# A change to a kernel

A Trainium2 kernel in raw Bass. Each change is traced through the code before it is run; then its result is given, and at the end why.

## The inputs

The reference program's inputs, by name, type and shape:

~~~text
L0_attn_x: float32 [2, 1024, 256]
L0_attn_Wq: float32 [256, 256]
L0_attn_bq: float32 [256]
L0_attn_Bq: float32 [16, 256]
L0_attn_Aq: float32 [256, 16]
L0_attn_Wk: float32 [256, 256]
L0_attn_bk: float32 [256]
L0_attn_Bk: float32 [16, 256]
L0_attn_Ak: float32 [256, 16]
L0_attn_Wv: float32 [256, 256]
L0_attn_bv: float32 [256]
L0_attn_Bv: float32 [16, 256]
L0_attn_Av: float32 [256, 16]
L0_attn_Wo: float32 [256, 256]
L0_attn_bo: float32 [256]
L0_attn_Bo: float32 [16, 256]
L0_attn_Ao: float32 [256, 16]
L0_ffn_W_q: float32 [256, 128]
L0_ffn_keys: float32 [2, 64, 64]
L0_ffn_down_embed: float32 [512, 256]
L0_ffn_up_embed: float32 [512, 256]
L0_ffn_gate_w: float32 [256, 1024]
L0_ffn_up_w: float32 [256, 1024]
L0_ffn_down_w: float32 [1024, 256]
~~~

## The kernel

This version passes the check below. Parts that the changes do not touch are left out, as marked.

~~~python
from contextlib import ExitStack
import concourse.bass as bass
from concourse import mybir
F32 = mybir.dt.float32
F32R = mybir.dt.float32r
ALU = mybir.AluOpType
ACT = mybir.ActivationFunctionType
AXIS_X = mybir.AxisListType.X
ds = bass.ds
P = 128
BATCH, SEQ, DIM = 2, 1024, 256
TOKENS = BATCH * SEQ
KT = DIM // P
TILES = TOKENS // P
JT = SEQ // P
CHUNK = 512
CHUNKS = TOKENS // CHUNK
CT = CHUNK // P
# ... lines 19 to 21 left out
INTER, EXPERTS, KEYS, RETRIEVAL, TOP = 1024, 512, 64, 128, 8
GRID_ROWS = EXPERTS // KEYS
FT = INTER // P
ET = EXPERTS // P
UNITS = FT + ET
EPS = 1e-5
HALF_INTER = INTER // 2
def product3(pe, out, w, x):
    last = len(w) - 1
    for k, ((w_hi, w_lo), (x_hi, x_lo)) in enumerate(zip(w, x)):
        pe.matmul(out, w_hi, x_hi, start=(k == 0), stop=False)
        pe.matmul(out, w_lo, x_hi, start=False, stop=False)
        done = pe.matmul(out, w_hi, x_lo, start=False, stop=(k == last))
    return done
# ... lines 36 to 43 stand in the diff
        self.mean = sb("norm_mean", [P, TILES], F32)
        self.var = sb("norm_var", [P, TILES], F32)
        self.rstd = sb("norm_rstd", [P, TILES], F32)
        self.xn = sb("norm_xn", [P, 2, PAIR_TILES, DIM], F32)
class Norm:
    def __init__(self, name, sem, space, halves):
        self.xhi, self.xlo = halves
        self.work, self.mean, self.var, self.rstd, self.xn = space.work, space.mean, space.var, space.rstd, space.xn
# ... lines 52 to 59 stand in the diff
        hi = self.xhi[:, :, :, :].rearrange("p k b s -> p k (b s)")
# ... lines 61 to 68 stand in the diff
    even_mean, odd_mean = some(stats[:, :, 1]), some(stats[:, :, 4])
    even_m2, odd_m2 = some(stats[:, :, 2]), some(stats[:, :, 5])
    work = [some(n.work[:, i, :]) for i in range(4)]
    done = batch * 7
    v.tensor_tensor(work[0], even_mean, odd_mean, ALU.add).then_inc(n.var_done, 1)
    v.tensor_tensor(work[1], even_mean, odd_mean, ALU.subtract).then_inc(n.var_done, 1)
    v.tensor_tensor(work[2], even_m2, odd_m2, ALU.add).then_inc(n.var_done, 1)
    v.wait_ge(n.var_done, done + 3)
    v.tensor_scalar(some(n.mean[:, :]), work[0], 0.5, None, ALU.mult).then_inc(n.var_done, 1)
    v.tensor_tensor(work[3], work[1], work[1], ALU.mult).then_inc(n.var_done, 1)
    v.wait_ge(n.var_done, done + 5)
    v.tensor_scalar(work[0], work[3], 0.25, EPS, ALU.mult, ALU.add).then_inc(n.var_done, 1)
    v.wait_ge(n.var_done, done + 6)
    v.scalar_tensor_tensor(out=some(n.var[:, :]), in0=work[2], scalar=1.0 / DIM, in1=work[0],
                           op0=ALU.mult, op1=ALU.add).then_inc(n.var_done, 1)
def deviations_on_gpsimd(pool, n, minus_half, some, batch):
    pool.wait_ge(n.var_done, (batch + 1) * 7)
    pool.tensor_tensor(some(n.rstd[:, :]), some(n.var[:, :]), some(minus_half), ALU.pow).then_inc(n.rstd_done, 1)
def normalize_on_vector(v, n, x_sb, q, tiles, batch):
    v.wait_ge(n.rstd_done, batch + 1)
    if q >= 2:
        v.wait_ge(n.turned, q - 1)
    for i, t in enumerate(tiles):
        v.tensor_scalar(n.xn[:, q % 2, i, :], x_sb[:, t, :], n.mean[:, t:t + 1], n.rstd[:, t:t + 1],
                        ALU.subtract, ALU.mult).then_inc(n.xn_done, 1)
def turn_on_tensor(pe, n, q, bank, ident):
    pe.wait_ge(n.xn_done, (q + 1) * PAIR_TILES)
# ... lines 96 to 100 left out
def by_halves(bank):
    return bank.rearrange("p (k i s) -> p k i s", k=KT, i=PAIR_TILES)
def by_features(bank):
    return bank.rearrange("p (k s) -> p k s", k=KT)
# ... lines 105 to 111 stand in the diff
        self.hi, self.lo = {"gate": wide[0], "up": wide[1]}, {"gate": wide[2], "up": wide[3]}
        self.late = [[block.rearrange("p (i x) -> p i x", i=JT // 2) for block in pair]
                     for pair in (blocks[4:6], blocks[6:8])]
        self.raw_in = {piece: sem(f"ffn_{piece}_in") for piece in self.PIECES}
        self.hi_done, self.lo_done = sem("ffn_weights_hi"), sem("ffn_weights_lo")
        self.lo_done_on_vector = sem("ffn_weights_lo_on_vector")
# ... lines 118 to 127 left out
    def views(self, piece):
# ... lines 129 to 131 left out
        w, half = piece[:-1], int(piece[-1])
        at = slice(half * HALF_INTER, (half + 1) * HALF_INTER)
        return self.hi[w][:, :, at], self.lo[w][:, :, at]
    def fetch(self, sp, dram, piece, raw):
        if not piece.startswith("late"):
            w, half = piece[:-1], int(piece[-1])
# ... lines 138 to 147 left out
    def load(self, sp, dram, piece):
        if piece.startswith("late") and int(piece[4:]) >= 2:
            sp.wait_ge(self.lo_done, self.order_on_gpsimd(f"late{int(piece[4:]) - 2}") + 1)
        self.fetch(sp, dram, piece, self.raw[piece]).then_inc(self.raw_in[piece], 16)
# ... lines 152 to 158 left out
    def load_again(self, sp, dram, i, places):
        if i >= 2:
            sp.wait_ge(self.again_lo, i - 1)
        self.fetch(sp, dram, self.AGAIN[i], self.raw_again(i, places)).then_inc(self.again_in[i % 2], 16)
    def round_again(self, act, i, places):
        act.wait_ge(self.again_in[i % 2], (i // 2 + 1) * 16)
        act.activation(self.views(self.AGAIN[i])[0], self.raw_again(i, places), ACT.Copy).then_inc(self.again_hi, 1)
    def subtract_again(self, pool, i, places):
        hi, lo = self.views(self.AGAIN[i])
        pool.wait_ge(self.again_hi, i + 1)
        pool.tensor_tensor(lo, self.raw_again(i, places), hi.bitcast(F32), ALU.subtract).then_inc(self.again_lo, 1)
    def round_on_scalar(self, act, piece):
        act.wait_ge(self.raw_in[piece], 16)
        act.activation(self.views(piece)[0], self.raw[piece], ACT.Copy).then_inc(self.hi_done, 1)
# ... lines 173 to 185 stand in the diff
    def __init__(self, nc, scope, sem, space):
        flat = space[:, :, :, :].rearrange("p a j d -> p (a j d)")
# ... lines 188 to 193 left out
        self.hi = {p: scope.enter_context(nc.sbuf_tensor(f"w{p}_hi", [P, KT, DIM], F32R)) for p in "qkv"}
        self.lo = {p: scope.enter_context(nc.sbuf_tensor(f"w{p}_lo", [P, KT, DIM], F32R)) for p in "qkv"}
        self.raw_in = sem("proj_weights_in")
        self.update_ready, self.whole_done = sem("proj_update_ready"), sem("proj_whole_done")
        self.hi_done, self.lo_done = sem("proj_w_hi_done"), sem("proj_w_lo_done")
    def load(self, sp, dram):
        for p in "qkv":
            sp.dma_start(self.whole[p], dram[f"w{p}_t"].rearrange("(k p) o -> p k o", p=P)
                         ).then_inc(self.raw_in, 16)
            sp.dma_start(self.lora_b[p], dram[f"lora_b{p}"]).then_inc(self.raw_in, 16)
            sp.dma_start(self.lora_a[p], dram[f"lora_a{p}_t"]).then_inc(self.raw_in, 16)
# ... lines 205 to 217 left out
    def round_on_scalar(self, act, i):
        p = "qkv"[i]
        act.wait_ge(self.whole_done, i + 1)
        act.activation(self.hi[p][:, :, :], self.whole[p], ACT.Copy).then_inc(self.hi_done, 1)
# ... lines 222 to 226 left out
    def split(self, p, at):
        return [(self.hi[p][:, k, at], self.lo[p][:, k, at]) for k in range(KT)]
class OutputProjection:
# ... lines 230 to 240 left out
    def load(self, sp, dram):
        sp.dma_start(self.w[:, :, :], dram["wo_t"].rearrange("(k p) o -> p k o", p=P)).then_inc(self.raw_in, 16)
        sp.dma_start(self.lora_b[:, :], dram["lora_bo"]).then_inc(self.raw_in, 16)
        sp.dma_start(self.lora_a[:, :], dram["lora_ao_t"]).then_inc(self.raw_in, 16)
# ... lines 245 to 249 left out
    def turn_on_tensor(self, pe, r, bank, attn_out, ident):
        for k in range(KT):
            for i in range(PAIR_TILES):
                b, j = divmod(2 * r + i, JT)
                at = (k * PAIR_TILES + i) * P
                turn = pe.transpose(bank[:, at:at + P], attn_out[:, k * BATCH + b, j, :], ident)
# ... lines 256 to 264 left out
class FfnSpace:
# ... lines 266 to 271 left out
            self.routes = sb("routes", [P, JT, 2, 2, KEYS])
            self.sums = sb("sums", [P, 2, 2, GRID_ROWS, KEYS])
            self.full = sb("full", [P, 2, KT, PAIR_TILES, P])
# ... lines 275 to 294 left out
        self.full_done, self.rows_done = sem_of(f"{name}_full_done"), sem_of(f"{name}_rows_done")
        self.rows_out = sem_of(f"{name}_rows_out")
    def routes_of(self, q):
        b, j = divmod(2 * q, JT)
        return self.routes[:, j:j + 2, b, :, :]
def routing_rows(pe, s, q, bank, weights_of):
    w = KEYS * 2
    for i in range(PAIR_TILES):
        for k in range(KT):
            rows = pe.matmul(bank[:, i * w:(i + 1) * w], s.full[:, q % 2, k, i, :], weights_of(i, k),
                             start=(k == 0), stop=(k == KT - 1))
    rows.then_inc(s.rows_done, 1)
class LastMix:
# ... lines 308 to 311 left out
    def turn_on_tensor(self, pe, bank, ident):
        pe.wait_ge(self.mixed_out, GROUPS)
        for qt in range(JT // 2):
            turn = pe.transpose(bank[:, qt * P:(qt + 1) * P], self.mixed[:, qt * P:(qt + 1) * P], ident)
# ... lines 316 to 332 left out
def ffn_block(block, sem_of, dram, keep, weights, layer, norm, space, raw=None, proj=None, project=None, last=None):
    first = layer == 0
    x_sb, ident = keep["x"], keep["ident"]
# ... lines 336 to 338 left out
    PIECES = weights.PIECES
    def sem(n):
        return sem_of(f"{name}_{n}")
    n, s = norm, space
    hi, lo = weights.hi, weights.lo
    routes, sums, full, out_rows, tanh, gated = s.routes, s.sums, s.full, s.out_rows, s.tanh, s.gated
# ... lines 345 to 347 left out
    gate_ps, up_ps, mix_ps, out_ps = s.gate_ps, s.up_ps, s.mix_ps, s.out_ps
    full_done, rows_done, rows_out = s.full_done, s.rows_done, s.rows_out
    if first:
# ... lines 351 to 357 stand in the diff
                  [out_rows[:, i, :] for i in range(2)])
    ones_set = sem("ones_set")
    scored, route_exp, scaled, grid_done = sem("scored"), sem("route_exp"), sem("scaled"), sem("grid_done")
    blended, clip_done, mix_turned = sem("blended"), sem("clip_done"), sem("mix_turned")
    gate_ready, up_ready = sem("gate_ready"), sem("up_ready")
    tanh_done, gated_done, hidden_done = sem("tanh_done"), sem("gated_done"), sem("hidden_done")
# ... lines 364 to 376 stand in the diff
    def pair_beside(u, later):
        return PAIR_AT.index(u - later) if not first and u - later in PAIR_AT else None
    def pair_bank(p, second):
        return (up_ps if p == 1 else mix_ps)[:, second, :]
    def pair_tiles(a, p):
        return a[:, JT + 2 * p:JT + 2 * p + 2]
# ... lines 383 to 402 stand in the diff
        c, place = divmod(u, UNITS)
        if first and c and 0 <= place - at < 2:
            return JT + 2 * (c - 1) + place - at
        return None
# ... lines 407 to 425 stand in the diff
            proj.load_biases(sp, dram)
        else:
            out_tiles = dram["out"].rearrange("(t p) d -> p t d", p=P)
            for c in range(CHUNKS):
                sp.wait_ge(x_updated, (c + 1) * CT)
                sp.dma_start(out_tiles[:, c * CT:(c + 1) * CT, :], x_sb[:, c * CT:(c + 1) * CT, :]
                             ).then_inc(stored, 16)
            sp.wait_ge(stored, CHUNKS * 16)
# ... lines 434 to 452 stand in the diff
                pe.wait_ge(last.group_out, 2 * GROUPS)
                pe.wait_ge(n.lo_done, JT // 2 - 1)
            elif p == 1:
                pe.wait_ge(hidden_done, PAIR_AT[1] - 1)
            else:
                pe.wait_ge(x_updated, (p - 1) * CT)
            project.turn_on_tensor(pe, JT // 2 + p, pair_bank(p, 0), last.attn_out, ident[:, :]
                                   ).then_inc(project.turned, 1)
        def output_product(p):
            pe.wait_ge(project.columns_done, p + 1)
            if p == 0:
                pe.wait_ge(n.lo_done, JT // 2)
            elif p == 1:
                pe.wait_ge(hidden_done, PAIR_AT[1])
# ... lines 467 to 483 left out
        def up_bank_free(u):
            c, m = divmod(u, UNITS)
            if u < 2:
                return
# ... lines 488 to 494 stand in the diff
                pe.wait_ge((n.lo_done, rows_out)[m], JT // 2 + 2)
            else:
                pe.wait_ge(hidden_done, u - 4)
        def mix_bank_free(u):
            c, e = u // UNITS, u % UNITS - FT
            if e == 0:
# ... lines 501 to 508 stand in the diff
                pe.wait_ge(x_updated, c * CT)
                if first and c == CHUNKS - 1:
                    pe.wait_ge(raw.whole_done, 3)
        def gate(u):
# ... lines 513 to 529 stand in the diff
            product3(pe, gate_ps[:, u % 2, :], gate_weight(m), n.tokens(c)).then_inc(gate_ready, 1)
        def up(u):
            c, m = divmod(u, UNITS)
            if first and c == 0 and m == 0:
                weights.wait_split(pe, "up0")
            elif first and c == 0 and m == FT // 2:
                weights.wait_split(pe, "up1")
            up_bank_free(u)
            product3(pe, up_ps[:, u % 2, :], up_weight(m), n.tokens(c)).then_inc(up_ready, 1)
# ... lines 539 to 545 left out
        def down(u):
            c, m = divmod(u, UNITS)
            piece = (m if m < FT else m - FT + 12) // 2
            if first and c == 0 and m % 2 == 0:
                weights.wait_split(pe, f"late{piece}")
# ... lines 551 to 558 stand in the diff
                at = slice(m % 2 * DIM + k * P, m % 2 * DIM + (k + 1) * P)
                w_hi, w_lo = weights.late_hi(piece)[:, at], weights.late_lo(piece)[:, at]
# ... lines 561 to 565 left out
        def turn_out(c):
            pe.wait_ge(out_copied, (c + 1) * KT)
            pe.wait_ge(hidden_done, (c + 1) * UNITS)
# ... lines 569 to 574 left out
        pe.wait_ge(keep["ident_done"], 2)
        if first:
            pe.wait_ge(wq_in, 16)
            pe.wait_ge(keys_in, 16)
            fold_ps = gate_ps[:, 0, :].rearrange("p (k t h y) -> p k t h y", k=KT, t=2, h=2)
            for half in range(2):
                for k in range(KT):
                    for t in range(2):
                        fold = pe.matmul(fold_ps[:, k, t, half, :], wq_rows[:, half, k * P:(k + 1) * P],
                                         keys_sb[:, t, :], start=True, stop=True)
# ... lines 585 to 594 stand in the diff
                pe.wait_ge(rows_out, JT // 2 - 1)
                last.turn_on_tensor(pe, out_ps[:, 0, :], ident[:, :])
            if pair_beside(u, 0) is not None:
# ... lines 598 to 613 stand in the diff
                    pe.wait_ge(x_updated, 3 * CT)
                if i == 2:
                    pe.wait_ge(raw.whole_done, 1)
                raw.update_on_tensor(pe, i, mix_ps[:, i % 2, :])
            if u >= DOWN_LAG:
# ... lines 619 to 624 stand in the diff
                pair_rows(pair_beside(u, 2))
        if first:
            for m in range(2):
                if m == 0:
                    pe.wait_ge(hidden_done, (CHUNKS - 1) * UNITS + FT)
                    pe.wait_ge(n.lo_done, JT + 2 * (CHUNKS - 1))
# ... lines 631 to 637 left out
        turn_out(CHUNKS - 1)
    @block.scalar
# ... lines 640 to 654 stand in the diff
            act.activation(s.routes_of(JT // 2 + p),
                           pair_bank(p, 1)[:, 0:4 * KEYS].rearrange("p (i h k) -> p i h k", i=PAIR_TILES, h=2),
                           ACT.Copy).then_inc(rows_out, 1)
# ... lines 658 to 670 left out
        def round_hidden(u):
            act.wait_ge(hidden_done, u + 1)
# ... lines 673 to 676 left out
        def copy_out(c):
            act.wait_ge(down_done, (c + 1) * UNITS)
            if c:
                act.wait_ge(out_turned, c)
# ... lines 681 to 696 stand in the diff
            gate_tanh(u)
            if u == 0 and not first:
                last.copy_on_scalar(act, out_ps[:, 0, :])
# ... lines 700 to 704 left out
            if pair_beside(u, 0) is not None:
                attention_columns(pair_beside(u, 0))
# ... lines 707 to 720 stand in the diff
                copy_out(u // UNITS - 1)
# ... lines 722 to 730 left out
    def _(pool):
        def split(piece):
            weights.subtract(pool, piece)
# ... lines 734 to 750 left out
        if first:
            pool.memset(ident[:, :], 0.0).then_inc(ident_zero, 1)
            pool.memset(keep["minus_half"][:, :], -0.5).then_inc(keep["ident_done"], 1)
            pool.wait_ge(ident_zero, 1)
            pool.affine_select(out=ident[:, :], in_=ident[:, :], compare_op=ALU.not_equal, fill=1.0, base=0,
                               pattern=[[-1, P]], channel_multiplier=1).then_inc(keep["ident_done"], 1)
            pool.wait_ge(keep["ident_done"], 2)
# ... lines 758 to 776 stand in the diff
                elif i in (6, 7):
                    clip(c, i - 6)
            p = pair_beside(u, 0)
# ... lines 780 to 784 left out
    def _(v):
        stats = keep["stats"]
        def statistics(t):
# ... lines 788 to 803 stand in the diff
            v.wait_ge(project.out_ready, p + 1)
# ... lines 805 to 808 left out
            v.wait_ge(keep["stats_done"], 2 * TILES + t + 2)
# ... lines 810 to 812 left out
        def pair_sums(c, jp, h):
            v.tensor_tensor(sums[:, jp, h, :, :],
                            r(c, jp)[:, 0, h, 0:GRID_ROWS].unsqueeze(2).broadcast_to([P, GRID_ROWS, KEYS]),
                            r(c, jp)[:, 1, h, :].unsqueeze(1).broadcast_to([P, GRID_ROWS, KEYS]),
# ... lines 817 to 825 stand in the diff
                    v.max(best[:, jp, b, h, :], r(c, jp)[:, b, h, :]).then_inc(scored, 1)
# ... lines 827 to 831 left out
            v.tensor_tensor(expo[:, jp, :, :, :].rearrange("p b h k -> p (b h) k"),
                            r(c, jp).rearrange("p b h k -> p (b h) k"),
                            best[:, jp, :, :, 0:1].rearrange("p b h o -> p (b h) o").broadcast_to([P, 4, KEYS]),
                            ALU.subtract).then_inc(scored, 1)
# ... lines 836 to 874 left out
        def unit(u):
# ... lines 876 to 891 left out
            v.tensor_tensor(hidden[:, u % HIDDEN_RING, :].rearrange("p (j i h) -> p j i h", j=2, h=2),
                            gated[:, :].rearrange("p (j i h) -> p j i h", j=2, h=2),
                            mix_ps[:, e % 2, :].rearrange("p (j h i) -> p j i h", j=2, h=2),
                            ALU.mult).then_inc(hidden_done, 1)
        def update(c):
            v.wait_ge(out_turned, c + 1)
            for tt in range(CT):
                v.scalar_tensor_tensor(out=x_sb[:, c * CT + tt, :],
                                       in0=mix_ps[:, tt // 2, tt % 2 * DIM:(tt % 2 + 1) * DIM], scalar=0.25,
                                       in1=x_sb[:, c * CT + tt, :], op0=ALU.mult, op1=ALU.add
                                       ).then_inc(x_updated, 1)
            if first:
# ... lines 904 to 935 stand in the diff
        for u in range(UNITS_ALL):
# ... lines 937 to 944 stand in the diff
                normalize(XN_AT[u])
# ... lines 946 to 952 stand in the diff
                normalize(JT // 2 + pair_beside(u, 1))
            if pair_beside(u, 2) is not None:
                low_parts(JT // 2 + pair_beside(u, 2))
# ... lines 956 to 968 left out
SLOTS = 4
# ... lines 970 to 975 left out
LAST = CHUNKS - 1
# ... lines 977 to 984 left out
class Projections:
    def __init__(self, sb, sem, raw, norm, blocks, v_rows):
        self.raw, self.norm, self.v_rows = raw, norm, v_rows
        by_features = [block.rearrange("p (k s) -> p k s", k=KT) for block in blocks]
# ... lines 989 to 992 left out
        self.ready, self.hi_done, self.lo_done = sem("proj_ready"), sem("proj_hi_done"), sem("proj_lo_done")
        self.rows_done, self.rows_out = sem("proj_rows_done"), sem("proj_rows_out")
# ... lines 995 to 1011 left out
    def round_on_scalar(self, act, m, bank):
        p, f, _ = self.what(m)
        if m == 0:
            act.wait_ge(self.bias_in, 32)
        act.wait_ge(self.ready, m + 1)
        act.activation(self.halves(m)[0], bank, ACT.Identity, bias=self.bias[p][:, f:f + 1]).then_inc(self.hi_done, 1)
# ... lines 1018 to 1041 left out
class Stacks:
# ... lines 1043 to 1045 left out
    def load_part(self, queue, proj, g, p, i):
        stack, hi, lo = {"q": self.q, "k": self.k}[p], proj.hi[p][batch_of(g)], proj.lo[p][batch_of(g)]
        part = {"q": (hi, hi, lo), "k": (hi, lo, hi)}[p][i]
# ... lines 1049 to 1052 left out
    def load(self, queue, proj, g, only="qk"):
        for p in only:
            for i in range(3):
                self.load_part(queue, proj, g, p, i)
def attention_block(nc, block, sem, dram, keep, attn, proj, norm, halves, weights, project, later, later_space):
# ... lines 1058 to 1094 left out
    with ExitStack() as scope:
# ... lines 1096 to 1143 left out
        mix_ps, out_ps = later_space.mix_ps, later_space.out_ps
        full, full_done = later_space.full, later_space.full_done
        rows_done, rows_out = later_space.rows_done, later_space.rows_out
# ... lines 1147 to 1151 left out
        def _(sp):
# ... lines 1153 to 1173 left out
            sp.wait_ge(proj.rows_done, TILES)
# ... lines 1175 to 1178 left out
            for g in range(GROUPS - 1):
# ... lines 1180 to 1182 left out
                if g + SLOTS < GROUPS:
                    sp.wait_ge(ring_in, element(g, SCORES - 1) + 1)
# ... lines 1185 to 1191 stand in the diff
                pool.memset(values[s][:, :, :, :], 0.0).then_inc(v_set, 1)
                pool.wait_ge(v_set, 2 * s + 1)
# ... lines 1194 to 1196 left out
            def load_values(g):
# ... lines 1198 to 1202 left out
                pool.wait_ge(proj.rows_out, (batch_of(g) + 1) * JT // 2)
# ... lines 1204 to 1257 left out
        def _(pe):
            ident = attn["ident"]
            def max_pair(g, m, j):
                qt, half, s = m // 2, m % 2, g % SLOTS
# ... lines 1262 to 1282 left out
            def turn_out(g):
                out = ring_slot(out_turn_element(g))
                pe.wait_ge(mixed_out, g + 1)
                for qt in range(KEY_TILES // 2):
                    turn = pe.transpose(out[:, qt * P:(qt + 1) * P], mixed[:, qt * P:(qt + 1) * P], ident)
                turn.then_inc(ring_in, 1)
            def score(g, i):
                kt, half, j, s = i // 4, i // 2 % 2, i % 2, g % SLOTS
# ... lines 1291 to 1358 left out
                turn_on_tensor(pe, norm, JT + 2 * LAST + q, front_bank("turn", q), ident)
# ... lines 1360 to 1408 left out
        def _(act):
# ... lines 1410 to 1416 left out
            def exponential(g, i):
                kt, half, j = i // 4, i // 2 % 2, i % 2
# ... lines 1419 to 1440 left out
            def high_parts(q):
                act.wait_ge(norm.turned, JT + 2 * LAST + q + 1)
                act.activation(norm.along(norm.xhi, LAST * CT + 2 * q), by_features(front_bank("turn", q)), ACT.Copy
                               ).then_inc(norm.hi_done, 1)
# ... lines 1445 to 1492 left out
        def _(v):
# ... lines 1494 to 1504 left out
                                maxima[:, g % 2, :, 1, :], ALU.max).then_inc(group_max, 1)
            def low_part(m):
# ... lines 1507 to 1515 stand in the diff
            last_rows(1)
            for m in range(6, 10):
                low_part(m)
            for q in range(2):
                t = LAST * CT + 2 * q
                v.wait_ge(norm.hi_done, JT + 2 * LAST + q + 1)
                v.tensor_tensor(norm.along(norm.xlo, t), by_features(front_bank("turn", q)),
                                norm.along(norm.xhi, t).bitcast(F32), ALU.subtract).then_inc(norm.lo_done, 1)
# ... lines 1524 to 1558 left out
def macaron(nc, dram):
    with ExitStack() as outer:
        def sb(name, shape, dt):
            return outer.enter_context(nc.sbuf_tensor(name, shape, dt))
        def sem(name):
            return outer.enter_context(nc.semaphore(name))
        keep = {
            "x": sb("x_sb", [P, TILES, DIM], F32),
            "ident": sb("ident", [P, P], F32),
            "minus_half": sb("minus_half", [P, TILES], F32),
            "route_w": sb("route_w", [P, KT, 2, 2, KEYS], F32),
            "stats": sb("stats", [P, TILES, 6], F32),
            "stats_done": sem("stats_done"),
# ... lines 1572 to 1577 left out
        weights = FfnWeights(sem, blocks)
        halves = [sb(f"ffn_x{i}", [P, KT, BATCH, SEQ], F32R) for i in ("hi", "lo")]
        space = NormSpace(sb)
        norm, later = Norm("norm0", sem, space, halves), Norm("norm1", sem, space, halves)
# ... lines 1582 to 1590 left out
        ffn_block(block, sem, dram, keep, weights, 1, later, later_space, project=project, last=last)
def kernel(L0_attn_x, L0_attn_Wq, L0_attn_bq, L0_attn_Bq, L0_attn_Aq, L0_attn_Wk, L0_attn_bk, L0_attn_Bk,
# ... lines 1593 to 1612 left out
    arrays, dram = {}, {}
    for name, a in laid.items():
        arrays[f"in_{name}"] = a = np.ascontiguousarray(a)
        dram[name] = nc.dram_tensor(f"in_{name}", a.shape, mybir.dt.from_np(a.dtype), kind="ExternalInput").ap()
    dram["out"] = nc.dram_tensor("out", (TOKENS, DIM), F32, kind="ExternalOutput").ap()
# ... lines 1618 to 1620 left out
~~~

## The check

Each version is built for the chip and then run in the instruction-level simulator with its race detector on. The run must end, and the outputs must be finite and agree with the reference within bounds. A version can fail by a data race, a semaphore race, a deadlock, NaN or inf, wrong values, a read of memory that it has not written, or a refusal by the build. The simulator fills memory that was never written with NaN and refuses most reads of bytes that still belong to an earlier tile.

## Change 1, to the kernel above

~~~diff
--- before.py
+++ after.py
@@ -36,8 +36,9 @@
 UNITS_ALL = CHUNKS * UNITS
 HIDDEN_RING, SPLIT_RING = 3, 3
 ROUTE_PAIRS = 2 * CHUNKS
-EARLY_PAIRS = JT // 2
 PAIR_TILES = 2
+STEP_TILE = (0, 2, 8, 4, 6, 10, 12, 14)
+CHUNK_ORDER = (0, 2, 1, 3)
 class NormSpace:
     def __init__(self, sb):
         self.work = sb("norm_work", [P, 4, TILES], F32)
@@ -52,8 +53,6 @@
         self.var_done, self.rstd_done = sem(f"{name}_var_done"), sem(f"{name}_rstd_done")
         self.xn_done, self.turned = sem(f"{name}_xn_done"), sem(f"{name}_turned")
         self.hi_done, self.lo_done = sem(f"{name}_hi_done"), sem(f"{name}_lo_done")
-    def across(self, part, j):
-        return part[:, :, :, j * P:(j + 1) * P]
     def along(self, part, t):
         return part[:, :, :, :].rearrange("p k b s -> p k (b s)")[:, :, t * P:(t + 2) * P]
     def tokens(self, c):
@@ -61,8 +60,6 @@
         lo = self.xlo[:, :, :, :].rearrange("p k b s -> p k (b s)")
         at = slice(c * CHUNK, (c + 1) * CHUNK)
         return [(hi[:, k, at], lo[:, k, at]) for k in range(KT)]
-def tiles_across(a, half):
-    return a.rearrange("p (b j) -> p b j", b=BATCH)[:, :, half * EARLY_PAIRS:(half + 1) * EARLY_PAIRS]
 def tiles_along(a, c):
     return a[:, c * CT:(c + 1) * CT]
 def variances_on_vector(v, n, stats, some, batch):
@@ -105,7 +102,7 @@
 class FfnWeights:
     PARTS = ("gate", "up")
     PIECES = ("gate0", "up0", "late0", "gate1", "up1") + tuple(f"late{i}" for i in range(1, JT))
-    ON_VECTOR = "up0"
+    ON_VECTOR = ("gate0", "up0")
     AGAIN = ("gate0", "gate1", "up0", "up1") + tuple(f"late{i}" for i in range(JT))
     def __init__(self, sem, blocks):
         wide = [block.rearrange("p (k f) -> p k f", k=KT) for block in blocks[0:4]]
@@ -173,13 +170,13 @@
     def subtract(self, engine, piece):
         hi, lo = self.views(piece)
         engine.wait_ge(self.hi_done, self.PIECES.index(piece) + 1)
-        done = self.lo_done_on_vector if piece == self.ON_VECTOR else self.lo_done
+        done = self.lo_done_on_vector if piece in self.ON_VECTOR else self.lo_done
         engine.tensor_tensor(lo, self.raw[piece], hi.bitcast(F32), ALU.subtract).then_inc(done, 1)
     def order_on_gpsimd(self, piece):
-        return [p for p in self.PIECES if p != self.ON_VECTOR].index(piece)
+        return [p for p in self.PIECES if p not in self.ON_VECTOR].index(piece)
     def wait_split(self, pe, piece):
-        if piece == self.ON_VECTOR:
-            pe.wait_ge(self.lo_done_on_vector, 1)
+        if piece in self.ON_VECTOR:
+            pe.wait_ge(self.lo_done_on_vector, self.ON_VECTOR.index(piece) + 1)
         else:
             pe.wait_ge(self.lo_done, self.order_on_gpsimd(piece) + 1)
 class RawProjections:
@@ -351,7 +348,8 @@
         wq_rows = hidden[0:RETRIEVAL // 2, 0, :].rearrange("p (h x) -> p h x", h=2)
         keys_sb = hidden[0:RETRIEVAL // 2, 1, 0:2 * KEYS].rearrange("p (t k) -> p t k", t=2)
         wq_in, keys_in = sem("wq_in"), sem("keys_in")
-        x_in = [sem(f"x_in{i}") for i in range(CHUNKS)]
+        X_PARTS = ((0, 2), (2, 4), (8, 12), (4, 8), (12, 16))
+        x_in = [sem(f"x_in{i}") for i in range(len(X_PARTS))]
         ident_zero, folded, fold_out = sem("ident_zero"), sem("folded"), sem("fold_out")
     weights.stand([sums[:, i, :, :, :].rearrange("p h a b -> p (h a b)") for i in range(2)],
                   [mix[:, i, :, :].rearrange("p h e -> p (h e)") for i in range(2)],
@@ -364,13 +362,10 @@
     hidden_hi_done, hidden_lo_done = sem("hidden_hi_done"), sem("hidden_lo_done")
     down_done = sem("down_done")
     out_copied, out_turned, x_updated, stored = sem("out_copied"), sem("out_turned"), sem("x_updated"), sem("stored")
-    def tiles_of(j):
-        return j, JT + j
-    if first:
-        ROUTE_AT = [[max(c * UNITS - 4, 0) + i for i in range(8)] for c in range(CHUNKS)]
-    else:
-        ROUTE_AT = [[3, 4, 4, 5, 5, 6, 6, 7], [12, 13, 14, 15, 16, 17, 18, 18]]
-        ROUTE_AT += [[c * UNITS - 4 + i for i in range(8)] for c in (2, 3)]
+    ROUTE_AT = [[3, 4, 4, 5, 5, 6, 6, 7], [12, 13, 14, 15, 16, 17, 18, 18]]
+    ROUTE_AT += [[c * UNITS - 4 + i for i in range(8)] for c in (2, 3)]
+    ROUTE_ROWS = (3, 6, 7, 8) if first else tuple(JT // 2 + c + 1 for c in range(CHUNKS))
+    TOKEN_STEPS = (2, 5, 6, 8) if first else tuple(2 * (c + 1) for c in range(CHUNKS))
     def routing_beside(u):
         return [(c, i) for c in range(CHUNKS) for i, at in enumerate(ROUTE_AT[c]) if at == u]
     PAIR_AT = (1, 8, 15, 27)
@@ -383,20 +378,25 @@
     def turn_bank(q):
         if not first:
             return pair_bank(q - JT // 2, 0)
-        return mix_ps[:, q % 2, :] if q < 6 else up_ps[:, q % 2, :]
+        if q >= JT:
+            return up_ps[:, q % 2, :]
+        return up_ps[:, 0, :] if q == 5 else mix_ps[:, q if q < 2 else 0, :]
+    def tile_of(q):
+        if not first:
+            return 2 * q
+        return STEP_TILE[q] if q < JT else 2 * (q - JT)
     def part_of(part, q):
-        return n.across(part, q) if first and q < JT else n.along(part, 2 * (q - JT) if first else 2 * q)
-    def turned_of(q):
-        return by_halves(turn_bank(q)) if first and q < JT else by_features(turn_bank(q))
-    def rows_bank(j):
-        return out_ps[:, j % 2, :] if j < EARLY_PAIRS else turn_bank(j)
-    TURN_AT = {0: 4, 1: 5, 8: 6, 9: 7} if first else {}
-    ROWS_AT = {3: 4, 4: 5, 10: 6, 11: 7} if first else {}
-    HI_AT = {0: 4, 1: 5, 8: 6, 9: 7} if first else {}
-    ROUTES_AT = {4: 4, 5: 5, 11: 6, 12: 7} if first else {}
-    LO_AT = {0: 4, 1: 5, 9: 6, 10: 7} if first else {}
-    XN_AT = {2: 6, 3: 7} if first else {}
-    SPLIT_AT = {0: 4, 1: 5, 2: 6, 3: 7, 4: 8, 5: 9, 6: 10, 7: 11}
+        return n.along(part, tile_of(q))
+    def rows_bank(q):
+        if q < 2:
+            return out_ps[:, q, :]
+        return up_ps[:, 1, :] if q == 5 else mix_ps[:, 1, :]
+    TURN_AT = {2: 2, 4: 3, 6: 4, 8: 5, 15: 6, 17: 7} if first else {}
+    ROWS_AT = {0: 0, 1: 1, 2: 2, 4: 3, 6: 4, 9: 5, 16: 6, 18: 7} if first else {}
+    ROUTES_AT = {1: 0, 2: 1, 3: 2, 5: 3, 7: 4, 10: 5, 17: 6, 19: 7} if first else {}
+    XN_AT = {0: 2, 3: 3, 5: 4, 7: 5, 11: 6, 13: 7} if first else {}
+    NORM_AT, NORM_POOL_AT = ({1: 2, 9: 3}, {0: 2, 9: 3}) if first else ({}, {})
+    SPLIT_AT = {u: u + 3 for u in range(9)}
     POST_TURN, POST_HI, POST_LO, POST_VAR, POST_RSTD, POST_XN = 8, 8, 9, 3, 4, 6
     LORA_AT = 3 * UNITS + 5
     def post_step(u, at):
@@ -407,19 +407,20 @@
     @block.sync
     def _(sp):
         if first:
-            sp.dma_start(wq_rows, dram["retrieval_t"].rearrange("(h d) x -> d h x", h=2)
-                         ).then_inc(wq_in, 16)
-            sp.dma_start(keys_sb, dram["keys"].rearrange("t d k -> d t k")).then_inc(keys_in, 16)
             x_tiles = dram["x"].rearrange("(t p) d -> p t d", p=P)
-            def load_x(c):
-                sp.dma_start(x_sb[:, c * CT:(c + 1) * CT, :], x_tiles[:, c * CT:(c + 1) * CT, :]
-                             ).then_inc(x_in[c], 16)
+            def load_x(i):
+                a, b = X_PARTS[i]
+                sp.dma_start(x_sb[:, a:b, :], x_tiles[:, a:b, :]).then_inc(x_in[i], 16)
             load_x(0)
+            load_x(1)
+            weights.load(sp, dram, "gate0")
+            weights.load(sp, dram, "up0")
             load_x(2)
-            for piece in PIECES[:6]:
+            weights.load(sp, dram, "late0")
+            load_x(3)
+            for piece in PIECES[3:6]:
                 weights.load(sp, dram, piece)
-            load_x(1)
-            load_x(3)
+            load_x(4)
             raw.load(sp, dram)
             for piece in PIECES[6:]:
                 weights.load(sp, dram, piece)
@@ -434,19 +435,28 @@
     @block.tensor
     def _(pe):
         def turn(q):
-            if 2 <= q < 6:
-                pe.wait_ge(n.lo_done, q - 1)
-            elif q >= 6:
+            if 2 <= q < 5:
+                pe.wait_ge(n.lo_done, q if q > 2 else 1)
+            elif q == 6:
+                pe.wait_ge(x_updated, CT)
+            elif q == 7:
+                pe.wait_ge(n.lo_done, 7)
+            elif q >= 5:
                 u = next(u for u in range(UNITS_ALL) if TURN_AT.get(u) == q or post_step(u, POST_TURN) == q)
                 pe.wait_ge(hidden_done, u - 1)
             turn_on_tensor(pe, n, q, turn_bank(q), ident[:, :])
-        def rows_product(j):
-            pe.wait_ge(full_done, j + 1)
-            if 2 <= j < EARLY_PAIRS:
-                pe.wait_ge(rows_out, j - 1)
-            if j >= EARLY_PAIRS:
-                pe.wait_ge(n.lo_done, j + 1)
-            routing_rows(pe, s, j, rows_bank(j), lambda i, k: keep["route_w"][:, k, i, :, :]
+        def rows_product(q):
+            pe.wait_ge(full_done, q + 1)
+            if q == 2:
+                pe.wait_ge(n.lo_done, 2)
+            elif q in (3, 4, 7):
+                pe.wait_ge(rows_out, q)
+            elif q == 5:
+                pe.wait_ge(hidden_done, FT)
+            elif q == 6:
+                pe.wait_ge(x_updated, CT)
+            b = tile_of(q) // JT
+            routing_rows(pe, s, q, rows_bank(q), lambda i, k: keep["route_w"][:, k, b, :, :]
                          .rearrange("p h k -> p (h k)"))
         def turn_attention(p):
             if p == 0:
@@ -488,7 +498,7 @@
             if m >= 2:
                 pe.wait_ge(hidden_done, u - 1)
             elif first and c == 1:
-                pe.wait_ge(rows_out, JT - 1 + m)
+                pe.wait_ge((n.lo_done, rows_out)[m], 6)
             elif first:
                 pe.wait_ge(n.lo_done, JT + 2 * (c - 2) + m + 1)
             elif c == 1:
@@ -501,8 +511,8 @@
                 pe.wait_ge(clip_done, 2 * (c + 1))
             if e >= 2:
                 pe.wait_ge(hidden_done, u - 1)
-            elif first and c == 0:
-                pe.wait_ge(rows_out, EARLY_PAIRS + 1 + e)
+            elif first and c < 2:
+                pe.wait_ge((n.lo_done, rows_out)[e], (5, 8)[c])
             elif not first and c < CHUNKS - 1:
                 pe.wait_ge((n.lo_done, rows_out)[e], JT // 2 + (1, 3, 4)[c])
             else:
@@ -513,17 +523,16 @@
             c, m = divmod(u, UNITS)
             if u >= 2:
                 pe.wait_ge(gated_done, u - 1)
+            if first and m == 0:
+                pe.wait_ge(n.lo_done, TOKEN_STEPS[c])
             if first and c == 0 and m == 0:
-                pe.wait_ge(n.lo_done, EARLY_PAIRS)
                 weights.wait_split(pe, "gate0")
             elif first and c == 0 and m == FT // 2:
                 weights.wait_split(pe, "gate1")
             elif first and c == 0 and m == FT:
                 weights.wait_split(pe, "late5")
-            elif first and c == 1 and m == 0:
-                pe.wait_ge(n.lo_done, JT)
             elif not first and m == 0:
-                pe.wait_ge(n.lo_done, 2 * (c + 1))
+                pe.wait_ge(n.lo_done, TOKEN_STEPS[c])
                 weights.wait_again(pe, "up1")
             elif not first and c == 0 and m == FT:
                 weights.wait_again(pe, "late5")
@@ -551,8 +560,10 @@
             if not first and c == 0 and m % 2 == 0:
                 weights.wait_again(pe, f"late{piece}")
             if u == 0:
-                pe.wait_ge(rows_out, EARLY_PAIRS)
-                if not first:
+                if first:
+                    pe.wait_ge(rows_out, 2)
+                else:
+                    pe.wait_ge(rows_out, JT // 2)
                     pe.wait_ge(last.copied, 1)
             pe.wait_ge(hidden_lo_done, u + 1)
             for k in range(KT):
@@ -585,10 +596,7 @@
             fold.then_inc(folded, 1)
             pe.wait_ge(fold_out, 1)
             turn(0)
-            for j in range(1, EARLY_PAIRS):
-                turn(j)
-                rows_product(j - 1)
-            rows_product(EARLY_PAIRS - 1)
+            turn(1)
         for u in range(UNITS_ALL):
             gate(u)
             if u == 0 and not first:
@@ -598,16 +606,14 @@
                 turn_attention(pair_beside(u, 0))
             if pair_beside(u, 2) is not None:
                 turn_pair(pair_beside(u, 2))
+            if u in TURN_AT:
+                turn(TURN_AT[u])
             if u % UNITS < FT:
                 up(u)
             else:
                 turn_mix(u)
-            if u in TURN_AT:
-                turn(TURN_AT[u])
             if post_step(u, POST_TURN) is not None:
                 turn(post_step(u, POST_TURN))
-            if u in ROWS_AT:
-                rows_product(ROWS_AT[u])
             if first and LORA_AT <= u < LORA_AT + 3:
                 i = u - LORA_AT
                 if i == 0:
@@ -619,6 +625,8 @@
                 if u % UNITS == DOWN_LAG and u > UNITS:
                     turn_out(u // UNITS - 1)
                 down(u - DOWN_LAG)
+            if u in ROWS_AT:
+                rows_product(ROWS_AT[u])
             if pair_beside(u, 0) is not None:
                 output_product(pair_beside(u, 0))
             if pair_beside(u, 2) is not None:
@@ -640,15 +648,17 @@
     def _(act):
         def high_parts(q):
             act.wait_ge(n.turned, q + 1)
-            if q < JT:
-                if q >= 2:
-                    act.wait_ge(rows_done, q - 1)
-                act.activation(full[:, q % 2, :, :, :], by_halves(turn_bank(q)), ACT.Copy).then_inc(full_done, 1)
-            act.activation(part_of(n.xhi, q), turned_of(q), ACT.Copy).then_inc(n.hi_done, 1)
-        def routes_out(j):
-            act.wait_ge(rows_done, j + 1)
-            act.activation(routes[:, j, :, :, :],
-                           rows_bank(j)[:, 0:4 * KEYS].rearrange("p (b h k) -> p b h k", b=2, h=2),
+            if q < JT and not (first and q < 2):
+                whole_parts(q)
+            act.activation(part_of(n.xhi, q), by_features(turn_bank(q)), ACT.Copy).then_inc(n.hi_done, 1)
+        def whole_parts(q):
+            if q >= 2:
+                act.wait_ge(rows_done, q - 1)
+            act.activation(full[:, q % 2, :, :, :], by_halves(turn_bank(q)), ACT.Copy).then_inc(full_done, 1)
+        def routes_out(q):
+            act.wait_ge(rows_done, q + 1)
+            act.activation(s.routes_of(tile_of(q) // 2),
+                           rows_bank(q)[:, 0:4 * KEYS].rearrange("p (i h k) -> p i h k", i=PAIR_TILES, h=2),
                            ACT.Copy).then_inc(rows_out, 1)
         def pair_routes_out(p):
             act.wait_ge(rows_done, JT // 2 + p + 1)
@@ -681,16 +691,19 @@
             for k in range(KT):
                 act.activation(out_rows[:, k, :], out_ps[:, k, :], ACT.Copy).then_inc(out_copied, 1)
         if first:
+            act.dma_start(wq_rows, dram["retrieval_t"].rearrange("(h d) x -> d h x", h=2)).then_inc(wq_in, 16)
+            act.dma_start(keys_sb, dram["keys"].rearrange("t d k -> d t k")).then_inc(keys_in, 16)
             act.wait_ge(folded, 1)
             act.activation(keep["route_w"][:, :, :, :, :].rearrange("p k t h y -> p (k t h y)"), gate_ps[:, 0, :],
                            ACT.Copy).then_inc(fold_out, 1)
+            weights.round_on_scalar(act, "gate0")
+            weights.round_on_scalar(act, "up0")
             high_parts(0)
-            weights.round_on_scalar(act, PIECES[0])
-            for j in range(1, EARLY_PAIRS):
-                high_parts(j)
-                weights.round_on_scalar(act, PIECES[j])
-                routes_out(j - 1)
-            routes_out(EARLY_PAIRS - 1)
+            high_parts(1)
+            for q in range(2):
+                act.wait_ge(n.lo_done, q + 1)
+                whole_parts(q)
+            weights.round_on_scalar(act, "late0")
         for u in range(UNITS_ALL):
             if u == 1 and not first:
                 act.wait_ge(weights.again_lo, len(weights.AGAIN))
@@ -707,14 +720,14 @@
             if pair_beside(u, 2) is not None:
                 high_parts(JT // 2 + pair_beside(u, 2))
                 pair_routes_out(pair_beside(u, 2))
+            if u in ROUTES_AT:
+                routes_out(ROUTES_AT[u])
+            if u in TURN_AT:
+                high_parts(TURN_AT[u])
             if first and u in SPLIT_AT:
                 weights.round_on_scalar(act, PIECES[SPLIT_AT[u]])
-            if u in HI_AT:
-                high_parts(HI_AT[u])
             if post_step(u, POST_HI) is not None:
                 high_parts(post_step(u, POST_HI))
-            if u in ROUTES_AT:
-                routes_out(ROUTES_AT[u])
             if first and LORA_AT + 1 <= u < LORA_AT + 4:
                 raw.round_on_scalar(act, u - LORA_AT - 1)
             if u % UNITS == 1 and u > UNITS:
@@ -758,19 +771,21 @@
         pool.memset(ones[:, :], 1.0).then_inc(ones_set, 1)
         power = keep["minus_half"][:, :]
         if first:
-            deviations_on_gpsimd(pool, n, power, lambda a: tiles_across(a, 0), 0)
-            split("gate0")
+            deviations_on_gpsimd(pool, n, power, lambda a: tiles_along(a, CHUNK_ORDER[0]), 0)
             split("late0")
-            deviations_on_gpsimd(pool, n, power, lambda a: tiles_across(a, 1), 1)
+            deviations_on_gpsimd(pool, n, power, lambda a: tiles_along(a, CHUNK_ORDER[1]), 1)
             split("gate1")
         for u in range(UNITS_ALL):
+            if u in NORM_POOL_AT:
+                i = NORM_POOL_AT[u]
+                deviations_on_gpsimd(pool, n, power, lambda a, i=i: tiles_along(a, CHUNK_ORDER[i]), i)
             if first and u == 1:
                 split("up1")
             if first and 2 <= u < 9:
                 split(f"late{u - 1}")
             if first and u >= UNITS and u % UNITS == POST_RSTD:
                 c = u // UNITS - 1
-                deviations_on_gpsimd(pool, n, power, lambda a, c=c: tiles_along(a, c), 2 + c)
+                deviations_on_gpsimd(pool, n, power, lambda a, c=c: tiles_along(a, c), CHUNKS + c)
             for c, i in routing_beside(u):
                 if i in (4, 5):
                     expert_grid(c, i - 4)
@@ -788,16 +803,15 @@
             v.bn_stats(stats[:, t, :], x_sb[:, t, :]).then_inc(keep["stats_done"], 1)
         def low_parts(q):
             v.wait_ge(n.hi_done, q + 1)
-            v.tensor_tensor(part_of(n.xlo, q), turned_of(q), part_of(n.xhi, q).bitcast(F32), ALU.subtract
-                            ).then_inc(n.lo_done, 1)
+            v.tensor_tensor(part_of(n.xlo, q), by_features(turn_bank(q)), part_of(n.xhi, q).bitcast(F32),
+                            ALU.subtract).then_inc(n.lo_done, 1)
         def normalize(q):
+            t = tile_of(q)
             if not first:
-                normalize_on_vector(v, n, x_sb, q, (2 * q, 2 * q + 1), q - JT // 2 + 1)
-            elif q < JT:
-                normalize_on_vector(v, n, x_sb, q, tiles_of(q), q // EARLY_PAIRS)
+                batch = q - JT // 2 + 1
             else:
-                t = 2 * (q - JT)
-                normalize_on_vector(v, n, x_sb, q, (t, t + 1), 2 + t // CT)
+                batch = CHUNK_ORDER.index(t // CT) if q < JT else CHUNKS + t // CT
+            normalize_on_vector(v, n, x_sb, q, (t, t + 1), batch)
         def add_pair(p):
             t = JT + 2 * p
             pair = x_sb[:, t:t + 2, :].rearrange("p i d -> p (i d)")
@@ -817,9 +831,7 @@
                             ALU.add).then_inc(scored, 1)
         def score_keys(c, jp):
             j = 2 * c + jp
-            v.wait_ge(rows_out, j + 1 if first else JT // 2 + c + 1)
-            if first and j == 0:
-                v.wait_ge(weights.lo_done, weights.order_on_gpsimd("gate0") + 1)
+            v.wait_ge(rows_out, ROUTE_ROWS[c])
             pair_sums(c, jp, 0)
             for b in range(2):
                 for h in range(2):
@@ -904,32 +916,25 @@
                 for tt in range(CT):
                     v.wait_ge(x_updated, c * CT + tt + 1)
                     statistics(c * CT + tt)
+        def look(i):
+            v.wait_ge(x_in[i], 16)
+            for t in range(*X_PARTS[i]):
+                statistics(t)
+        def numbers(i):
+            v.wait_ge(keep["stats_done"], (i + 1) * CT)
+            variances_on_vector(v, n, stats, lambda a: tiles_along(a, CHUNK_ORDER[i]), i)
         if first:
-            def look(c):
-                v.wait_ge(x_in[c], 16)
-                for t in range(c * CT, (c + 1) * CT):
-                    statistics(t)
             look(0)
-            look(2)
-            counted = TILES // 2
-            v.wait_ge(keep["stats_done"], counted)
-            variances_on_vector(v, n, stats, lambda a: tiles_across(a, 0), 0)
+            look(1)
+            numbers(0)
+            weights.subtract(v, "gate0")
             normalize(0)
             normalize(1)
-            for j in range(EARLY_PAIRS):
-                if j == 2:
-                    look(1)
-                if j == 3:
-                    look(3)
-                if j == 1:
-                    weights.subtract(v, "up0")
-                low_parts(j)
-                if j + 2 < EARLY_PAIRS:
-                    normalize(j + 2)
-            v.wait_ge(keep["stats_done"], counted + TILES // 2)
-            variances_on_vector(v, n, stats, lambda a: tiles_across(a, 1), 1)
-            normalize(EARLY_PAIRS)
-            normalize(EARLY_PAIRS + 1)
+            weights.subtract(v, "up0")
+            low_parts(0)
+            low_parts(1)
+            look(2)
+            numbers(1)
         else:
             last.write_on_vector(v)
             v.wait_ge(keep["x_biased"], CHUNKS)
@@ -937,8 +942,11 @@
             unit(u)
             if u:
                 low_part(u - 1)
-            if u in LO_AT:
-                low_parts(LO_AT[u])
+            if u in TURN_AT:
+                low_parts(TURN_AT[u])
+            if u in NORM_AT:
+                look(NORM_AT[u] + 1)
+                numbers(NORM_AT[u])
             if post_step(u, POST_LO) is not None:
                 low_parts(post_step(u, POST_LO))
             if u in XN_AT:
@@ -946,7 +954,7 @@
             if first and u >= UNITS and u % UNITS == POST_VAR:
                 c = u // UNITS - 1
                 v.wait_ge(keep["stats_done"], TILES + (c + 1) * CT)
-                variances_on_vector(v, n, stats, lambda a, c=c: tiles_along(a, c), 2 + c)
+                variances_on_vector(v, n, stats, lambda a, c=c: tiles_along(a, c), CHUNKS + c)
             if post_step(u, POST_XN) is not None:
                 normalize(post_step(u, POST_XN))
             if pair_beside(u, 1) is not None:
@@ -1185,7 +1193,7 @@
                     stacks[g % SLOTS].load(sp, proj, g + SLOTS)
         @block.gpsimd
         def _(pool):
-            deviations_on_gpsimd(pool, norm, keep["minus_half"][:, :], lambda a: tiles_along(a, LAST), 2 + LAST)
+            deviations_on_gpsimd(pool, norm, keep["minus_half"][:, :], lambda a: tiles_along(a, LAST), CHUNKS + LAST)
             pool.memset(one_rows[:, :], 1.0).then_inc(ones_set, 1)
             pool.memset(minus_one[:, :], -1.0).then_inc(ones_set, 1)
             for s in range(SLOTS):
@@ -1507,9 +1515,9 @@
                 proj.low_on_vector(v, m, front_bank("product", m))
             def last_rows(q):
                 t = LAST * CT + 2 * q
-                normalize_on_vector(v, norm, keep["x"], JT + 2 * LAST + q, (t, t + 1), 2 + LAST)
+                normalize_on_vector(v, norm, keep["x"], JT + 2 * LAST + q, (t, t + 1), CHUNKS + LAST)
             v.wait_ge(keep["stats_done"], 2 * TILES)
-            variances_on_vector(v, norm, keep["stats"], lambda a: tiles_along(a, LAST), 2 + LAST)
+            variances_on_vector(v, norm, keep["stats"], lambda a: tiles_along(a, LAST), CHUNKS + LAST)
             low_part(4)
             low_part(5)
             last_rows(0)
~~~

### Trace

1. The hunks, in order.
- Constants: `EARLY_PAIRS` goes; `STEP_TILE` and `CHUNK_ORDER` arrive.
- `Norm.across` and `tiles_across` go.
- `ON_VECTOR` becomes ("gate0", "up0"), changing `order_on_gpsimd` and `wait_split`.
- `x_in` becomes five semaphores over `X_PARTS`.
- `ROUTE_AT`, `ROUTE_ROWS` and `TOKEN_STEPS` are redefined; new `turn_bank`, `tile_of`, `rows_bank` and step tables.
- Sync load order changes; the `wq_rows` and `keys_sb` DMAs move to scalar.
- Tensor: new waits in `turn`, `rows_product`, the up and mix bank guards, `gate` and `down`; turns move before `up`, rows after `down`.
- Scalar: `whole_parts` is split out; prologue and loop are reordered.
- Pool: batches by chunk, `NORM_POOL_AT`.
- Vector: `look`, `numbers`, `NORM_AT`; `score_keys` loses its gate0 wait.
- Later norm batches move from 2+c to CHUNKS+c, in attention too.

2. Tile tables. Steps q=0..7 start at tiles 0,2,8,4,6,10,12,14. Chunk 0 is q0,q1; chunk 1 is q3,q4; chunk 2 is q2,q5; chunk 3 is q6,q7. `TOKEN_STEPS` (2,5,6,8) covers each chunk's last step. Routing group c needs sequence tiles 2c and 2c+1 of both batches: {q0,q2}, {q1,q5}, {q3,q6}, {q4,q7}, hence rows_out 3,6,7,8, which is `ROUTE_ROWS`. `routes_of(tile_of(q) // 2)` for tile 8 gives b=1, j=0. The rows use `b = tile_of(q) // JT`, so both tiles of a pair take that batch's weights, as index i did before.

3. Norm batches. `look` covers 2,2,4,4,4 tiles, and `numbers(i)` waits stats_done 4,8,12,16, met by tiles 0-3, 8-11, 4-7, 12-15 in order. Batches 0..3 run, then 4,5,6 and attention's 7; var_done multiples of 7 stay dense. `normalize(3)` takes batch index(1)=2, `normalize(5)` batch 1, `normalize(6)` batch 3. All agree.

4. Prologue. Can it stall? Tensor folds, waits `fold_out`, then turns 0 and 1 into mix_ps 0 and 1. Scalar rounds gate0 and up0 after the fold; vector needs hi_done 1 before `normalize(0)`, and that comes from scalar without any turn. Next come `high_parts(0)`, `high_parts(1)`, vector subtracts up0 and makes the low parts, and scalar then waits `n.lo_done` q+1 before `whole_parts(q)`. That wait also keeps scalar and vector off one PSUM bank. No cycle.

5. Pool at u=0 waits var_done 21, produced by vector at u=1. Does vector's unit 0 or 1 need pool work still behind that wait? Before it pool has split late0 and gate1; up1 is needed by `up(4)`, late1 by `down(2)`, and routing grids start at u=5. The gate1 split needs hi_done 4 from scalar u=0, reachable after gate(0). The pool wait at u=9 needs vector's `numbers(3)` at u=9; all splits end at u=8 and the next grid is u=16. No printed line closes a cycle.

6. Mix banks in chunk 0. `turn(2)` at u=2 writes mix_ps 0: lo_done 1, and scalar's read in `whole_parts(0)` is covered because `rows_product(0)` on the same queue waited full_done 1. `rows_product(2)` writes mix_ps 1 after lo_done 2, with full_done 2 taken at u=1. `turn(3)` waits lo_done 3, `turn(4)` lo_done 4; rows 3 and 4 wait rows_out 3 and 4. `turn_mix(8)` waits lo_done 5, `turn_mix(9)` rows_out 5: exactly the last readers of those banks.

7. Up banks. `turn(5)` at u=8 uses up_ps 0 with hidden_done 7, past unit 6, that bank's last user. `rows_product(5)` at u=9 uses up_ps 1 with hidden_done 8, past unit 7. `up(12)` waits lo_done 6 and `up(13)` rows_out 6. Post turn 8 at u=20 waits hidden_done 19, past unit 18. Ordered.

8. Chunk 1 of mix_ps. `turn_out(0)` fills both banks and `update(0)` reads them; `turn(6)` at u=15 and `rows_product(6)` at u=16 wait x_updated 4. Does `turn(6)` precede its own `turn_out`? That depends on `DOWN_LAG`, whose value is left out. Layer 1's `turn_attention(2)`, also at u=15 and before the down step, already waits x_updated 4, so the lag is at most 2. `turn(7)` waits lo_done 7, `rows_product(7)` rows_out 7, and `turn_mix(20)` and `turn_mix(21)` wait lo_done 8 and rows_out 8.

9. `down(0)` waits rows_out 2, needing `rows_product(1)`, which sits after the down step of u=1. With lag 2, down(0) comes at u=2 and is served by `routes_out(1)` at scalar u=2, after only gate_tanh(2) among printed needs. With lag 1 it would hang; the printed lines do not fix the value. Vector's `low_part(u - 1)` after `unit(u)` suits a lag of 2, since lag 1 would stall tensor on hidden_lo_done each unit.

10. Buffers. `full[q % 2]` is rewritten after rows_done q-1, so the reader q-2 is finished. `xn[q % 2]` waits turned q-1, and turns stay in q order. `routes_out` order 0..7 matches rows order.

11. The removed gate0 wait. If raw gate0 stands in `sums`, `pair_sums` overwrites it at u=3. Its readers are scalar's rounding, awaited through hi_done by `subtract`, and the subtract itself, now earlier on vector and known complete to it through `xn_done`, `n.turned` and the `n.hi_done` wait of `low_parts(0)`. up0 was already subtracted on vector. The mapping of pieces to `sums` is left out. Pool grids at u=5,6 follow pool's own gate1 and up1 splits.

12. Weight loads. `order_on_gpsimd` gives late0=0, gate1=1, up1=2, late1=3; pool subtracts in that order. late2's load waits 1, late3's waits 4. `SPLIT_AT` rounds late5 at u=6 and pool splits it at u=6, before gate(8). `lo_done_on_vector` rises gate0 then up0, matching 1 and 2.

13. Moved DMAs. Activation-queue loads are HWDGE, plain copies, legal; the tensor waits on `wq_in` and `keys_in` remain. `hidden`'s first unit write follows gate(0), hence the fold. Other uses of removed names would lie in left-out lines.

14. Layer 1 keeps its values: `tile_of` 2q, ROUTE_ROWS 5..8, TOKEN_STEPS 2..8, `by_features` turn views.

15. Weighing: every printed reuse meets a wait covering its last reader, and counts are consistent. The riskiest new access is `turn(6)` into mix_ps 0 between `update(0)` and `turn_mix(20)`, closed by `pe.wait_ge(x_updated, CT)` and the lo_done 8 wait. The remaining doubt is a hang through the unseen lag. A pass is expected.

Verdict before the run: it passes the check (chance of passing: 82 in 100).

### Result

The version passed the check. It also gave the right result on a Trainium2 chip.

## Why change 1 passed

A near version failed with a data race:

~~~text
PsumBankConflict: PSUM bank conflict (core 0): Activation READ(ffn0_mix_ps) and the earlier DVE READ(ffn0_mix_ps) both use PSUM bank 4, partitions 0-31, and nothing orders them: the earlier instruction is DVE instruction #18 and engine Activation is only synchronized with DVE instructions through #16.
Prior Instruction I-1870 : DVE TensorTensor wait:S[norm0_hi_done]>=1 out=[dt.float32r@ffn_xlo_set:[[4096, 128], [2048, 2], [1, 256]]] in=[dt.float32@ffn0_mix_ps_set:[[1024, 128], [1, 512]], dt.float32@ffn_xhi_set:[[4096, 128], [2048, 2], [1, 256]]] op=AluOpType.subtract  update:S[norm0_lo_done]++1
[cut]
~~~

From that version to this one:

~~~diff
--- before.py
+++ after.py
@@ -649,4 +649,6 @@
         def high_parts(q):
             act.wait_ge(n.turned, q + 1)
+            if q < JT and not (first and q < 2):
+                whole_parts(q)
             act.activation(part_of(n.xhi, q), by_features(turn_bank(q)), ACT.Copy).then_inc(n.hi_done, 1)
         def whole_parts(q):
@@ -699,6 +701,7 @@
             high_parts(0)
             high_parts(1)
-            whole_parts(0)
-            whole_parts(1)
+            for q in range(2):
+                act.wait_ge(n.lo_done, q + 1)
+                whole_parts(q)
             weights.round_on_scalar(act, "late0")
         for u in range(UNITS_ALL):
@@ -717,5 +720,4 @@
             if pair_beside(u, 2) is not None:
                 high_parts(JT // 2 + pair_beside(u, 2))
-                whole_parts(JT // 2 + pair_beside(u, 2))
                 pair_routes_out(pair_beside(u, 2))
             if u in ROUTES_AT:
@@ -723,5 +725,4 @@
             if u in TURN_AT:
                 high_parts(TURN_AT[u])
-                whole_parts(TURN_AT[u])
             if first and u in SPLIT_AT:
                 weights.round_on_scalar(act, PIECES[SPLIT_AT[u]])
~~~

The easiest place to break was a turned pair's PSUM bank in `turn_bank(q)`. For q < `JT` it has three readers: `high_parts` and `whole_parts` on scalar, and `low_parts` on vector. For q = 0 and 1 the new prologue runs `whole_parts` after `high_parts`, while vector's `low_parts` waits only for `hi_done`. The line `act.wait_ge(n.lo_done, q + 1)` puts scalar's second read after vector's. For q from 2 to 7, `whole_parts(q)` stands before the activation that increments `hi_done`, so vector's read follows both scalar reads on that FIFO engine.

In the near version both protections were missing. I-1870 waits `norm0_hi_done` ≥ 1 and reads `ffn0_mix_ps`: it is `low_parts(0)`. The Activation instruction's line is cut, but the read can only be `whole_parts(0)`: `high_parts(0)` is ordered before I-1870 by `hi_done`, and `high_parts(1)` and `whole_parts(1)` read the other bank of `mix_ps`. The counts fit: 4 statistics, 7 variance operations, the gate0 subtract and 4 normalizations make 16, which scalar reaches through `n.turned`; the up0 subtract is 17 and `low_parts(0)` is 18. The same order for later pairs was not reported there.

The deciding rule is the Trainium skill's PSUM page: two engines must not access one bank × quadrant at once, reads against reads included. The simulator's check enforces it, and this version was also right on the chip.

The trace in hindsight. Step 4 decided it: it names the `n.lo_done` wait that "keeps scalar and vector off one PSUM bank", which the near version lacked. One gap remains: step 6 never states that for q ≥ 2 `whole_parts(q)` precedes the `hi_done` increment, the other half of the protection. Step 15 calls `turn(6)` riskiest; the near run broke at a scalar read unordered with `low_parts(0)` instead.

Steps 8, 9 and 11 rest partly on left-out lines: `DOWN_LAG` and the mapping of pieces to `sums`. The pass settles step 9's doubt about a hang, since a lag of 1 would put the `down(0)` wait for `rows_out` 2 ahead of `rows_product(1)`. No run shows the mapping directly.

To carry over. When a change splits or reorders reads of one PSUM bank between ScalarE and VectorE, check that a semaphore orders every pair of them, reads included, and that an increment standing for one read comes after all the reads it must cover.
